# PSUM layout of the layer-0 attention phase rearranged to make room for extra clock-warming matmuls, and more of them in the layer-2 source attention

A Trainium2 kernel in raw Bass, reviewed for correctness before it was run.

## The reference

~~~python
import numpy as np
import jax
import jax.numpy as jnp
def _softmax(x, axis=-1):
    return jax.nn.softmax(x, axis=axis)
def _gelu(x):
    return jax.nn.gelu(x, approximate=True)
def _silu(x):
    return jax.nn.silu(x)
def _sigmoid(x):
    return jax.nn.sigmoid(x)
def _layernorm(x, axis=-1, eps=1e-05):
    m = jnp.mean(x, axis=axis, keepdims=True)
    v = jnp.var(x, axis=axis, keepdims=True)
    return (x - m) / jnp.sqrt(v + eps)
def _scatter_add(tgt, idx, src, axis=0):
    return tgt.at[idx].add(src)
def _segment_sum(src, seg, n):
    return jax.ops.segment_sum(src, seg, n)
kernel_name = 'mk_gnn_preln_d4_gnn_r8_c51b7b'
def setup_inputs(seed: int=0):
    np.random.seed(seed)
    _w = jnp.asarray
    def _rec_inputs():
        import jax
        import jax.numpy as jnp
        _gk = jax.random.key(seed)
        x = -0.0005121 + 1.001 * jax.random.normal(jax.random.fold_in(_gk, 1), (12500, 64), jnp.float32)
        src = jax.random.randint(jax.random.fold_in(_gk, 2), (400000,), 0, 12500, jnp.int32)
        dst = jnp.minimum((12500 * jax.random.uniform(jax.random.fold_in(_gk, 3), (400000,)) ** 2.0).astype(jnp.int32), 99999)
        _o = jnp.argsort(dst, stable=True)
        src = src[_o]
        dst = dst[_o]
        edge_attr_16 = 0.000254156 + 0.999948 * jax.random.normal(jax.random.fold_in(_gk, 11), (400000, 16), jnp.float32)
        edge_attr_64 = -2.25437e-05 + 0.999858 * jax.random.normal(jax.random.fold_in(_gk, 12), (400000, 64), jnp.float32)
        return (x, src, dst, edge_attr_16, edge_attr_64)
    x, src, dst, edge_attr_16, edge_attr_64 = _rec_inputs()
    def _L0_gnn_setup():
        import jax, jax.numpy as jnp
        import numpy as np
        N, E = (6250, 100000)
        NODE_DIM, EDGE_DIM, HEADS = (64, 16, 4)
        C = NODE_DIM // HEADS
        NEG_SLOPE = 0.2
        BN_EPS = 1e-05
        key = jax.random.key(seed)
        ks = jax.random.split(key, 12)
        glorot = lambda k, shape: jax.random.normal(k, shape, jnp.float32) * np.sqrt(2.0 / (shape[0] + shape[-1]))
        return {'x': jax.random.normal(ks[0], (N, NODE_DIM), jnp.float32), 'edge_index': jax.random.randint(ks[1], (2, E), 0, N, jnp.int32), 'edge_attr': jax.random.normal(ks[2], (E, EDGE_DIM), jnp.float32), 'W_l': glorot(ks[3], (NODE_DIM, HEADS * C)), 'b_l': jnp.zeros((HEADS * C,), jnp.float32), 'W_r': glorot(ks[4], (NODE_DIM, HEADS * C)), 'b_r': jnp.zeros((HEADS * C,), jnp.float32), 'W_e': glorot(ks[5], (EDGE_DIM, HEADS * C)), 'att': glorot(ks[6], (HEADS, C)), 'bias': jnp.zeros((HEADS * C,), jnp.float32), 'gamma': jnp.ones((NODE_DIM,), jnp.float32), 'beta': jnp.zeros((NODE_DIM,), jnp.float32)}
    _L0_gnn_all = _L0_gnn_setup()
    _L0_gnn_in = {k: v for k, v in _L0_gnn_all.items() if k in ('W_l', 'b_l', 'W_r', 'b_r', 'W_e', 'att', 'bias', 'gamma', 'beta')}
    del _L0_gnn_all
    def _L1_gnn_setup():
        import jax, jax.numpy as jnp
        import numpy as np
        N_NODES = 12500
        N_EDGES = 200000
        IN_CH = 64
        OUT_CH = 64
        key = jax.random.key(seed)
        ks = jax.random.split(key, 6)
        x = jax.random.normal(ks[0], (N_NODES, IN_CH), dtype=jnp.float32)
        edge_index = jax.random.randint(ks[1], (2, N_EDGES), 0, N_NODES, dtype=jnp.int64)
        W1 = jax.random.normal(ks[2], (2 * IN_CH, OUT_CH), dtype=jnp.float32) * (1.0 / np.sqrt(2 * IN_CH))
        b1 = jnp.zeros((OUT_CH,), dtype=jnp.float32)
        W2 = jax.random.normal(ks[3], (OUT_CH, OUT_CH), dtype=jnp.float32) * (1.0 / np.sqrt(OUT_CH))
        b2 = jnp.zeros((OUT_CH,), dtype=jnp.float32)
        return {'x': x, 'edge_index': edge_index, 'W1': W1, 'b1': b1, 'W2': W2, 'b2': b2}
    _L1_gnn_all = _L1_gnn_setup()
    _L1_gnn_in = {k: v for k, v in _L1_gnn_all.items() if k in ('W1', 'b1', 'W2', 'b2')}
    del _L1_gnn_all
    def _L2_gnn_setup():
        import jax, jax.numpy as jnp
        import numpy as np
        N, E, D, ED = (6250, 100000, 64, 16)
        H1 = 2 * D + ED
        def _forward(x, edge_weights, W_att1, b_att1, W_att2, b_att2, W_lin, b_lin, W_ih, b_ih, W_hh, b_hh, edge_idx):
            num_nodes = x.shape[0]
            src = edge_idx[0]
            dst = edge_idx[1]
            lin_x = x @ W_lin.T + b_lin
            feat = jnp.concatenate([x[src], edge_weights, x[dst]], axis=1)
            h = jax.nn.relu(feat @ W_att1.T + b_att1)
            scores = (h @ W_att2.T + b_att2)[:, 0]
            m = jax.ops.segment_max(scores, src, num_segments=num_nodes)
            e = jnp.exp(scores - m[src])
            denom = jax.ops.segment_sum(e, src, num_segments=num_nodes)
            alpha = e / denom[src]
            msg = jax.ops.segment_sum(alpha[:, None] * lin_x[dst], src, num_segments=num_nodes)
            gi = x @ W_ih.T + b_ih
            gh = msg @ W_hh.T + b_hh
            i_r, i_z, i_n = jnp.split(gi, 3, axis=1)
            h_r, h_z, h_n = jnp.split(gh, 3, axis=1)
            r = jax.nn.sigmoid(i_r + h_r)
            z = jax.nn.sigmoid(i_z + h_z)
            n = jnp.tanh(i_n + r * h_n)
            new_h = (1.0 - z) * n + z * msg
            deg = jax.ops.segment_sum(jnp.ones_like(scores), src, num_segments=num_nodes)
            return jnp.where(deg[:, None] > 0, new_h, x)
        key = jax.random.key(seed)
        ks = jax.random.split(key, 16)
        s = 0.05
        inp = {'x': jax.random.normal(ks[0], (N, D), jnp.float32), 'edge_idx': jax.random.randint(ks[1], (2, E), 0, N, jnp.int64), 'edge_weights': jax.random.normal(ks[2], (E, ED), jnp.float32), 'W_att1': jax.random.normal(ks[3], (H1, H1), jnp.float32) * s, 'b_att1': jnp.zeros((H1,), jnp.float32), 'W_att2': jax.random.normal(ks[4], (1, H1), jnp.float32) * s, 'b_att2': jnp.zeros((1,), jnp.float32), 'W_lin': jax.random.normal(ks[5], (D, D), jnp.float32) * s, 'b_lin': jnp.zeros((D,), jnp.float32), 'W_ih': jax.random.normal(ks[6], (3 * D, D), jnp.float32) * s, 'b_ih': jnp.zeros((3 * D,), jnp.float32), 'W_hh': jax.random.normal(ks[7], (3 * D, D), jnp.float32) * s, 'b_hh': jnp.zeros((3 * D,), jnp.float32)}
        return inp
    _L2_gnn_all = _L2_gnn_setup()
    _L2_gnn_in = {k: v for k, v in _L2_gnn_all.items() if k in ('W_att1', 'b_att1', 'W_att2', 'b_att2', 'W_lin', 'b_lin', 'W_ih', 'b_ih', 'W_hh', 'b_hh')}
    del _L2_gnn_all
    def _L3_gnn_setup():
        import jax, jax.numpy as jnp
        import numpy as np
        LN_EPS = 1e-05
        key = jax.random.key(seed)
        ks = jax.random.split(key, 8)
        N, E, D = (12500, 125000, 64)
        node_feats = jax.random.normal(ks[0], (N, D), dtype=jnp.float32)
        edge_feats = jax.random.normal(ks[1], (E, D), dtype=jnp.float32)
        edge_index = jax.random.randint(ks[2], (2, E), 0, N, dtype=jnp.int64)
        W1 = jax.random.normal(ks[3], (D, 2 * D), dtype=jnp.float32) / np.sqrt(D)
        b1 = jnp.zeros((2 * D,), dtype=jnp.float32)
        ln_g = jnp.ones((2 * D,), dtype=jnp.float32)
        ln_b = jnp.zeros((2 * D,), dtype=jnp.float32)
        W2 = jax.random.normal(ks[4], (2 * D, D), dtype=jnp.float32) / np.sqrt(2 * D)
        b2 = jnp.zeros((D,), dtype=jnp.float32)
        eps = jnp.zeros((1,), dtype=jnp.float32)
        return {'node_feats': node_feats, 'edge_feats': edge_feats, 'W1': W1, 'b1': b1, 'ln_g': ln_g, 'ln_b': ln_b, 'W2': W2, 'b2': b2, 'eps': eps, 'edge_index': edge_index, 'num_nodes': 12500}
    _L3_gnn_all = _L3_gnn_setup()
    _L3_gnn_in = {k: v for k, v in _L3_gnn_all.items() if k in ('W1', 'b1', 'ln_g', 'ln_b', 'W2', 'b2', 'eps')}
    del _L3_gnn_all
    return {'x': x, 'src': src, 'dst': dst, 'edge_attr_16': edge_attr_16, 'edge_attr_64': edge_attr_64, 'L0_gnn_W_l': _L0_gnn_in['W_l'], 'L0_gnn_b_l': _L0_gnn_in['b_l'], 'L0_gnn_W_r': _L0_gnn_in['W_r'], 'L0_gnn_b_r': _L0_gnn_in['b_r'], 'L0_gnn_W_e': _L0_gnn_in['W_e'], 'L0_gnn_att': _L0_gnn_in['att'], 'L0_gnn_bias': _L0_gnn_in['bias'], 'L0_gnn_gamma': _L0_gnn_in['gamma'], 'L0_gnn_beta': _L0_gnn_in['beta'], 'L1_gnn_W1': _L1_gnn_in['W1'], 'L1_gnn_b1': _L1_gnn_in['b1'], 'L1_gnn_W2': _L1_gnn_in['W2'], 'L1_gnn_b2': _L1_gnn_in['b2'], 'L2_gnn_W_att1': _L2_gnn_in['W_att1'], 'L2_gnn_b_att1': _L2_gnn_in['b_att1'], 'L2_gnn_W_att2': _L2_gnn_in['W_att2'], 'L2_gnn_b_att2': _L2_gnn_in['b_att2'], 'L2_gnn_W_lin': _L2_gnn_in['W_lin'], 'L2_gnn_b_lin': _L2_gnn_in['b_lin'], 'L2_gnn_W_ih': _L2_gnn_in['W_ih'], 'L2_gnn_b_ih': _L2_gnn_in['b_ih'], 'L2_gnn_W_hh': _L2_gnn_in['W_hh'], 'L2_gnn_b_hh': _L2_gnn_in['b_hh'], 'L3_gnn_W1': _L3_gnn_in['W1'], 'L3_gnn_b1': _L3_gnn_in['b1'], 'L3_gnn_ln_g': _L3_gnn_in['ln_g'], 'L3_gnn_ln_b': _L3_gnn_in['ln_b'], 'L3_gnn_W2': _L3_gnn_in['W2'], 'L3_gnn_b2': _L3_gnn_in['b2'], 'L3_gnn_eps': _L3_gnn_in['eps']}
def reference(x, src, dst, edge_attr_16, edge_attr_64, L0_gnn_W_l, L0_gnn_b_l, L0_gnn_W_r, L0_gnn_b_r, L0_gnn_W_e, L0_gnn_att, L0_gnn_bias, L0_gnn_gamma, L0_gnn_beta, L1_gnn_W1, L1_gnn_b1, L1_gnn_W2, L1_gnn_b2, L2_gnn_W_att1, L2_gnn_b_att1, L2_gnn_W_att2, L2_gnn_b_att2, L2_gnn_W_lin, L2_gnn_b_lin, L2_gnn_W_ih, L2_gnn_b_ih, L2_gnn_W_hh, L2_gnn_b_hh, L3_gnn_W1, L3_gnn_b1, L3_gnn_ln_g, L3_gnn_ln_b, L3_gnn_W2, L3_gnn_b2, L3_gnn_eps):
    import jax
    import jax.numpy as jnp
    def _L0_gnn_ref(x, edge_index, edge_attr, W_l, b_l, W_r, b_r, W_e, att, bias, gamma, beta):
        import jax, jax.numpy as jnp
        import numpy as np
        N, E = (6250, 100000)
        NODE_DIM, EDGE_DIM, HEADS = (64, 16, 4)
        C = NODE_DIM // HEADS
        NEG_SLOPE = 0.2
        BN_EPS = 1e-05
        src, dst = (edge_index[0], edge_index[1])
        n = x.shape[0]
        xl = (x @ W_l + b_l).reshape(n, HEADS, C)
        xr = (x @ W_r + b_r).reshape(n, HEADS, C)
        e = (edge_attr @ W_e).reshape(-1, HEADS, C)
        g = jax.nn.leaky_relu(xl[src] + xr[dst] + e, NEG_SLOPE)
        logits = jnp.einsum('ehc,hc->eh', g, att)
        amax = jax.ops.segment_max(logits, dst, num_segments=n)
        ex = jnp.exp(logits - amax[dst])
        denom = jax.ops.segment_sum(ex, dst, num_segments=n)
        alpha = ex / (denom[dst] + 1e-16)
        msg = xl[src] * alpha[..., None]
        out = jax.ops.segment_sum(msg, dst, num_segments=n).reshape(n, HEADS * C) + bias
        mean = out.mean(axis=0)
        var = out.var(axis=0)
        out = (out - mean) * jax.lax.rsqrt(var + BN_EPS) * gamma + beta
        return jax.nn.gelu(out + x, approximate=False)
    def _L1_gnn_ref(x, edge_index, W1, b1, W2, b2):
        import jax, jax.numpy as jnp
        import numpy as np
        N_NODES = 12500
        N_EDGES = 200000
        IN_CH = 64
        OUT_CH = 64
        src = edge_index[0]
        dst = edge_index[1]
        x_i = x[dst]
        x_j = x[src]
        edge_features = jnp.concatenate([x_i, x_j - x_i], axis=-1)
        h = jax.nn.relu(edge_features @ W1 + b1)
        edge_messages = h @ W2 + b2
        out = jax.ops.segment_max(edge_messages, dst, num_segments=x.shape[0])
        return jnp.where(jnp.isfinite(out), out, jnp.zeros_like(out))
    def _L2_gnn_ref(x, edge_idx, edge_weights, W_att1, b_att1, W_att2, b_att2, W_lin, b_lin, W_ih, b_ih, W_hh, b_hh):
        import jax, jax.numpy as jnp
        import numpy as np
        N, E, D, ED = (6250, 100000, 64, 16)
        H1 = 2 * D + ED
        def _forward(x, edge_weights, W_att1, b_att1, W_att2, b_att2, W_lin, b_lin, W_ih, b_ih, W_hh, b_hh, edge_idx):
            num_nodes = x.shape[0]
            src = edge_idx[0]
            dst = edge_idx[1]
            lin_x = x @ W_lin.T + b_lin
            feat = jnp.concatenate([x[src], edge_weights, x[dst]], axis=1)
            h = jax.nn.relu(feat @ W_att1.T + b_att1)
            scores = (h @ W_att2.T + b_att2)[:, 0]
            m = jax.ops.segment_max(scores, src, num_segments=num_nodes)
            e = jnp.exp(scores - m[src])
            denom = jax.ops.segment_sum(e, src, num_segments=num_nodes)
            alpha = e / denom[src]
            msg = jax.ops.segment_sum(alpha[:, None] * lin_x[dst], src, num_segments=num_nodes)
            gi = x @ W_ih.T + b_ih
            gh = msg @ W_hh.T + b_hh
            i_r, i_z, i_n = jnp.split(gi, 3, axis=1)
            h_r, h_z, h_n = jnp.split(gh, 3, axis=1)
            r = jax.nn.sigmoid(i_r + h_r)
            z = jax.nn.sigmoid(i_z + h_z)
            n = jnp.tanh(i_n + r * h_n)
            new_h = (1.0 - z) * n + z * msg
            deg = jax.ops.segment_sum(jnp.ones_like(scores), src, num_segments=num_nodes)
            return jnp.where(deg[:, None] > 0, new_h, x)
        return _forward(x, edge_weights, W_att1, b_att1, W_att2, b_att2, W_lin, b_lin, W_ih, b_ih, W_hh, b_hh, edge_idx)
    def _L3_gnn_ref(node_feats, edge_feats, W1, b1, ln_g, ln_b, W2, b2, eps, edge_index, num_nodes):
        import jax, jax.numpy as jnp
        import numpy as np
        LN_EPS = 1e-05
        message = jax.nn.relu(node_feats[edge_index[1]] + edge_feats)
        message_reduce = jax.ops.segment_sum(message, edge_index[0], num_segments=num_nodes)
        h = (1.0 + eps) * node_feats + message_reduce
        x = h @ W1 + b1
        mu = jnp.mean(x, axis=-1, keepdims=True)
        var = jnp.mean(jnp.square(x - mu), axis=-1, keepdims=True)
        x = (x - mu) * jax.lax.rsqrt(var + LN_EPS) * ln_g + ln_b
        x = jax.nn.relu(x)
        return x @ W2 + b2
    edge_index = jnp.stack([src, dst])
    h = jnp.maximum(_layernorm(x, axis=-1), 0.0)
    x = x + _L0_gnn_ref(h, edge_index, edge_attr_16, L0_gnn_W_l, L0_gnn_b_l, L0_gnn_W_r, L0_gnn_b_r, L0_gnn_W_e, L0_gnn_att, L0_gnn_bias, L0_gnn_gamma, L0_gnn_beta)
    h = jnp.maximum(_layernorm(x, axis=-1), 0.0)
    x = x + _L1_gnn_ref(h, edge_index, L1_gnn_W1, L1_gnn_b1, L1_gnn_W2, L1_gnn_b2)
    h = jnp.maximum(_layernorm(x, axis=-1), 0.0)
    x = x + _L2_gnn_ref(h, edge_index, edge_attr_16, L2_gnn_W_att1, L2_gnn_b_att1, L2_gnn_W_att2, L2_gnn_b_att2, L2_gnn_W_lin, L2_gnn_b_lin, L2_gnn_W_ih, L2_gnn_b_ih, L2_gnn_W_hh, L2_gnn_b_hh)
    h = jnp.maximum(_layernorm(x, axis=-1), 0.0)
    x = x + _L3_gnn_ref(h, edge_attr_64, L3_gnn_W1, L3_gnn_b1, L3_gnn_ln_g, L3_gnn_ln_b, L3_gnn_W2, L3_gnn_b2, L3_gnn_eps, edge_index, 12500)
    return x
_drawn_inputs = setup_inputs
def setup_inputs(seed=0):
    import zlib
    import numpy as np
    out = dict(_drawn_inputs(seed))
    spreads = {'L0_gnn_b_l': (0.0, 0.546),
     'L0_gnn_b_r': (0.0, 0.533),
     'L0_gnn_bias': (0.0, 2.0),
     'L0_gnn_gamma': (1.0, 0.2),
     'L0_gnn_beta': (0.0, 0.1),
     'L1_gnn_b1': (0.0, 0.284),
     'L1_gnn_b2': (0.0, 0.1),
     'L2_gnn_b_att1': (0.0, 2.0),
     'L2_gnn_b_lin': (0.0, 0.394),
     'L2_gnn_b_ih': (0.0, 0.345),
     'L2_gnn_b_hh': (0.0, 0.765),
     'L3_gnn_b1': (0.0, 2.0),
     'L3_gnn_ln_g': (1.0, 0.2),
     'L3_gnn_ln_b': (0.0, 0.1),
     'L3_gnn_b2': (0.0, 0.1)}
    factors = {'L2_gnn_W_att1': 8.0, 'L2_gnn_W_att2': 8.0, 'L2_gnn_W_hh': 5.486}
    for name, (base, spread) in spreads.items():
        noise = np.random.default_rng([zlib.crc32(name.encode()), seed]).standard_normal(out[name].shape)
        drawn = base * np.exp(spread * noise) if base else spread * noise
        out[name] = jnp.asarray(drawn.astype(out[name].dtype))
    for name, factor in factors.items():
        out[name] = (out[name] * factor).astype(out[name].dtype)
    return out
~~~

## The kernel before

This version passed the check below.

Parts that the change does not touch are left out, as marked.

~~~python
from contextlib import ExitStack, contextmanager
import numpy as np
import concourse.bass as bass
from concourse import mybir
F32 = mybir.dt.float32
BF16 = mybir.dt.bfloat16
I32 = mybir.dt.int32
I16 = mybir.dt.int16
ALU = mybir.AluOpType
ACT = mybir.ActivationFunctionType
AX = mybir.AxisListType
P = 128
D = 64
DE = 16
T = 4
GE = T * P
SLOTS = 4
ATT = 2 * D + DE
REC = 82
EA16, EA64 = 2, 2 + DE
BIG = 1.0e30
PAD = 2 * GE
LOW = 2.0 ** 99
AHEAD = 8
FAR = 1 << 20
FAR16 = 20000
SORT_T = 5
HEADS = 4
# ... lines 29 to 87 left out
ROWS = {}
# ... lines 89 to 92 left out
def program(nc, x, src, dst, ea16, ea64, rowvec, wtab0, w_e, wtab1, w2, wtab2, watt_e, wgru, bgru, w1, w3, out):
    N, E = x.shape[0], src.shape[0]
    NBLK = -(-N // P)
    NB = NBLK + NBLK % 2
    assert E % (P * SORT_T) == 0 and NB < P and D == x.shape[1]
    NG = (E + NBLK * (GE - 1)) // GE
    NG = -(-NG // AHEAD) * AHEAD
    EPP = E // P
    last_rows = N - P * (NBLK - 1)
    with ExitStack() as top:
        def dram(name, shape, dt=F32):
            return nc.dram_tensor(name, shape, dt).ap()
        def sb_in(ctx, name, shape, dt=F32):
            return ctx.enter_context(nc.sbuf_tensor(name, shape, dt))
        def ps_in(ctx, name, shape, dt=F32):
            return ctx.enter_context(nc.psum_tensor(name, shape, dt))
        held = []
        def sem_in(ctx, name):
            held.append(nc.alloc_semaphore(name))
# ... lines 112 to 139 left out
        X = sb("X", [P, NB, D])
        H = sb("H", [P, NB, D])
# ... lines 142 to 145 left out
        PTW = (NB + 1) * 3 * ATT
        raw = sb("PT", [P, PTW], BF16)
        KEPT = 4 * EPP
# ... lines 149 to 159 left out
        NSTEP = EPP // SORT_T
        ROUNDS = NG // SLOTS
# ... lines 162 to 164 left out
        with phase() as ctx:
# ... lines 166 to 182 left out
            def _(dve):
# ... lines 184 to 192 left out
                dve.tensor_copy(iota_b[:], ii[:]).then_inc(s_cast, 1)
                dve.tensor_copy(identb[:], ident[:]).then_inc(s_cast, 1)
            @block.sync
            def _(sp):
# ... lines 197 to 211 left out
        with phase() as ctx:
            BR = P // 3
            NR = -(-NBLK // BR)
# ... lines 215 to 265 left out
            NSL = -(-NG // 512)
            RUN = min(80, NB * D // REC)
# ... lines 268 to 270 left out
            with nc.Block() as block:
# ... lines 272 to 445 left out
                def _(pe):
                    pe.wait_ge(s_pre, 1)
                    pe.matmul(ps_f[:, 0:P], firstk[:].broadcast_to([P, P]), ident[:], start=True, stop=True).then_inc(s_fr, 1)
                    for i in range(NR):
                        def column_sums(j, u):
# ... lines 451 to 459 left out
                    for i in range(NR):
                        pe.matmul(ps_c[:, 1, BR * i:BR * i + per[i]], below[i][0:K3, EPP - 1:EPP].broadcast_to([K3, P]), pick[0:K3, 0:per[i]],
                                  start=True, stop=True)
                    pe.wait_ge(s_lb, 1)
                    pe.matmul(ps_c[:, 0, :], bound[:, 3:4].broadcast_to([P, P]), ident[:], start=True, stop=True).then_inc(s_ct, 1)
                    pe.wait_ge(s_past, 1)
                    nt = 0
                    for o, w in ((0, None), (1, None), (0, 1)):
                        for c in range(NSL):
# ... lines 469 to 471 left out
                            lhs = ones[:] if w is None else cols[:, 0, 1:2].broadcast_to([P, P])
                            pe.matmul(ps_g[:, nt % 2, 0:b - a], lhs, past[:, o, a:b], start=True, stop=True).then_inc(s_psg, 1)
                    pe.wait_ge(s_tab, 3 * NSL)
                    pe.wait_ge(s_dig, NR)
                    for i in range(NR):
                        def places(j, u):
                            b = j + BR * i
                            pe.wait_ge(s_m2, b + 1)
                            for h, cs in enumerate(halves):
                                at_least(pe, s_place, b * len(halves) - (len(halves) - 1 - h))
                                for x, y in cs:
                                    pe.matmul(ps_all[:, x:y], sub[:], mask[:, u, x:y], start=True, stop=False)
                                    mm = pe.matmul(ps_all[:, x:y], sel[0:K3, bass.ds(j, 1)].broadcast_to([K3, P]), dig[i][0:K3, x:y], start=False, stop=True)
                                mm.then_inc(s_rank[h], 1)
                        by_two(pe, per[i], places)
        ACC = sb("ACC", [P, NB + 1, HEADS * (D // HEADS + 1)])
# ... lines 488 to 530 left out
        def node_tables(layer, weights, width, n_gather, table, fold=False):
            n_pt = width - n_gather
            PT = PT2 if layer == 2 else PT1
            with phase() as ctx:
# ... lines 535 to 538 left out
                rest = sb_in(ctx, f"rest{layer}", [P, n_pt])
                ps_t = ps_in(ctx, f"ps_t{layer}", [P, 2, 512])
                ps_w = ps_in(ctx, f"ps_w{layer}", [P, 2, 512])
                s_w, s_one, s_fold, s_hb, s_t, s_hT, s_mm, s_st, s_p0, s_r, s_p1, s_pt = (sem_in(ctx, f"{n}{layer}") for n in (
                    "weights_landed", "ones_row", "weights_folded", "block_copied", "block_turned", "turned_copied", "rows_ready", "rows_staged",
                    "first_part", "first_rest", "second_part", "rows_kept"))
                s_out = [sem_in(ctx, f"rows_stored{layer}_{k}") for k in range(2)]
                with nc.Block() as block:
# ... lines 547 to 557 left out
                    def _(dve):
# ... lines 559 to 565 left out
                        def keep(b, k, r):
                            dve.wait_ge(s_st, b + 1)
                            part = [PT[:, bass.ds(b, 1), i, 0:n_pt].rearrange("p a d -> p (a d)") for i in range(3)]
                            settle(dve)
                            dve.tensor_copy(part[0], ps_w[:, k, n_gather:width]).then_inc(s_p0, 1)
                            dve.wait_ge(s_p0, b + 1)
                            at_least(dve, s_pt, b)
                            dve.tensor_tensor(rest[:], ps_w[:, k, n_gather:width], part[0], ALU.subtract).then_inc(s_r, 1)
                            dve.wait_ge(s_r, b + 1)
                            settle(dve)
# ... lines 576 to 580 left out
                    def _(pe):
# ... lines 582 to 584 left out
                        def body(b, k, r):
# ... lines 586 to 591 left out
                            at_least(pe, s_pt, b - 1)
                            pe.matmul(ps_w[:, k, 0:width], hT[:, k, :], w[:], start=True, stop=True).then_inc(s_mm, 1)
                        steps(pe, NB, body, 2)
                    @block.scalar
                    def _(act):
                        def body(b, k, r):
# ... lines 598 to 601 left out
                            at_least(act, s_out[k], r * 16)
                            act.copy(staged[:, k, :], ps_w[:, k, 0:n_gather]).then_inc(s_st, 1)
                        steps(act, NB, body, 2)
        def attention(layer, order, table, heads, width, we, n_val):
            R = table.shape[1]
            PT = PT2 if layer == 2 else PT1
            VC = n_val // heads + 1
# ... lines 609 to 612 left out
            with phase() as ctx:
# ... lines 614 to 624 left out
                    rs = sbl("rs", [P, SLOTS, T, REC], I32)
                    key, idx = rs[:, :, :, 0:1], rs[:, :, :, 1:2]
                    ea_in = rs[:].bitcast(F32)[:, :, :, EA16:EA16 + DE]
                    ea = sbl("ea", [P, SLOTS, T, DE])
                    n_loads = 1
                if layer == 0:
                    G, oh, Gv = in_place_of_h(ctx, (f"G{layer}", R), (f"oh{layer}", P), (f"Gv{layer}", R))
                else:
                    G, oh = in_place_of_h(ctx, (f"G{layer}", R), (f"oh{layer}", P))
                    Gv = G
                s_kept = seml("gathered_kept")
                lo = sbl("lo", [P, T])
                ohb = sbl("ohb", [P, 2, T, P], BF16)
                ohN = sbl("ohN", [P, SLOTS, T, P], BF16)
                pen = sbl("pen", [P, SLOTS, T, P], BF16)
                eaT = sbl("eaT", [T * DE, P])
                z = sbl("z", [P, T, width])
                za = sbl("za", [P, T, width]) if layer == 0 else None
                lg = sbl("lg", [P, 2, T, heads])
                lgp = sbl("lgp", [P, T, 2, heads], BF16)
                lgT = sbl("lgT", [2 * heads, T * P], BF16)
                sel = sbl("sel", [2 * heads, heads, P], BF16)
                junk = sbl("junk", [P, 2, T, P], BF16)
                gm = sbl("gm", [P, heads])
                mn = sbl("mn", [P, heads])
                mnp = sbl("mnp", [P, 2, heads], BF16)
                df = sbl("df", [P, heads])
                corr = sbl("corr", [P, 2, heads])
                dd = sbl("dd", [P, T, heads])
                ss = sbl("ss", [P, T, heads])
                V = sbl("V", [P, T, heads, VC])
                M = sbl("M", [P, NB + 1, heads])
                ps_oh = ps_in(ctx, f"ps_oh{layer}", [P, 2 * T, P], BF16)
                ps_ea = ps_in(ctx, f"ps_ea{layer}", [P, 512])
                ps_lT = ps_in(ctx, f"ps_lT{layer}", [P, 2 * T * P], BF16)
                ps_z = ps_in(ctx, f"ps_z{layer}", [P, banks, 512])
                n_lb = min(heads, 2)
                ps_lb = ps_in(ctx, f"ps_lb{layer}", [P, n_lb, T, P])
                ps_m = ps_in(ctx, f"ps_m{layer}", [P, 512])
                ps_a = ps_in(ctx, f"ps_a{layer}", [P, 512])
                zv = [ps_z[:, b, 0:tpb * width].rearrange("p (t c) -> p t c", t=tpb) for b in range(banks)]
                s_w, s_mi, s_eac = seml("ea_weights"), seml("maxima_set"), seml("ea_together")
                s_ld = [seml(f"edges_landed{k}_") for k in range(SLOTS)]
                s_g = [seml(f"gathered{k}_") for k in range(SLOTS)]
                (s_wz, s_lo, s_oh, s_oh32, s_ohT, s_ohN, s_pen, s_eaP, s_eaT, s_z, s_add, s_act, s_mul, s_lg0, s_lg, s_lp0, s_lp, s_lT, s_lTc, s_sel, s_mn, s_df, s_mb, s_corr,
                 s_me, s_d0, s_d, s_p, s_V, s_acc, s_sc, s_done, s_mh, s_ml) = (seml(n) for n in (
                    "ea_weights_zero", "local_key", "onehot", "onehot_32", "onehot_turned", "onehot_nodes", "penalty", "ea_turned", "ea_ready", "edge_rows",
                    "rows_added", "activated", "weighted", "score_sum", "score", "score_high", "score_low", "score_turned", "score_rows", "selector", "new_max", "max_step", "max_stored", "rescale",
                    "edge_max", "score_less_max", "exponent", "weight", "values", "group_sums", "acc_rescaled", "group_done", "max_high", "max_low"))
                s_lb = [seml(f"scores_spread{h}_") for h in range(heads)]
                if layer == 0:
                    filler = scatter_fill(ctx, 2, 0, (1, 3), (2, 0), (1, 0), ROUNDS)
                else:
                    filler = None
                s_gm = [seml(f"group_max{h}_") for h in range(heads)]
                with nc.Block() as block:
                    @block.sync
                    def _(sp):
                        sp.wait_ge(s_wz, 1)
                        for t in range(T):
                            sp.dma_start(w[t * DE:(t + 1) * DE, t, :], we).then_inc(s_w, 16)
                        def body(g, k, r):
                            at_least(sp, s_lo, g - SLOTS + 1)
                            settle(sp)
                            at_least(sp, s_g[k], r * (16 * T))
                            at_least(sp, s_eac if layer else s_eaP, g - SLOTS + 1)
                            settle(sp)
                            if layer == 0:
                                e = sp.value_load(goff[0:1, bass.ds(g, 1)], min_val=0, max_val=E)
                                sp.dma_start(key[:, k, :, 0], keyp[bass.ds(e + 1, GE)].rearrange("(p t) -> p t", p=P)).then_inc(s_ld[k], 16)
                                sp.dma_start(idx[:, k, :, 0], srcp[bass.ds(e, GE)].rearrange("(p t) -> p t", p=P)).then_inc(s_ld[k], 16)
                                sp.dma_start(ea[:, k], eap[bass.ds(e, GE), :].rearrange("(p t) c -> p t c", p=P)).then_inc(s_ld[k], 16)
# ... lines 697 to 725 left out
                    def _(dve):
# ... lines 727 to 803 left out
                        def exponents(g, k, r):
# ... lines 805 to 807 left out
                            dve.tensor_tensor(dd[:].rearrange("p t h -> p (t h)"), lg[:, q].rearrange("p t h -> p (t h)"),
                                              ps_m[:, 0:T * heads], ALU.subtract).then_inc(s_d0, 1)
                            dve.wait_ge(s_d0, g + 1)
                            dve.tensor_scalar(dd[:], dd[:], 1.0, None, ALU.min).then_inc(s_d, 1)
# ... lines 812 to 852 left out
                    def _(pe):
                        pe.wait_ge(s_w, 16 * T)
                        pe.wait_ge(s_sel, 1)
                        def turn(g, k, r):
# ... lines 857 to 859 left out
                            for t in range(T):
                                mm = pe.transpose(ps_oh[:, t, :], ohb[:, q, t, :], identb[:])
                            mm.then_inc(s_ohT, 1)
                            if layer == 0:
# ... lines 864 to 867 left out
                            settle(pe)
                            mm = pe.transpose(ps_ea[0:T * DE, 0:P], ea[:, k], ident[:])
                            mm.then_inc(s_eaP, 1)
                        def turn_scores(g, k, r):
                            pe.wait_ge(s_lp, g + 1)
                            at_least(pe, s_lTc, g)
                            for t in range(T):
                                mm = pe.transpose(ps_lT[0:2 * heads, t * P:(t + 1) * P], lgp[:, t].rearrange("p a h -> p (a h)"), identb[:])
                            mm.then_inc(s_lT, 1)
                        def spread(g, k, r, some):
                            pe.wait_ge(s_lTc, g + 1)
                            for h in some:
                                if h >= n_lb:
                                    pe.wait_ge(s_gm[h - n_lb], g + 1)
                                else:
                                    at_least(pe, s_gm[max(j for j in range(heads) if j % n_lb == h)], g)
                                pe.matmul(ps_lb[:, h % n_lb].rearrange("p t e -> p (t e)"), sel[:, h, :], lgT[:], start=True, stop=True).then_inc(s_lb[h], 1)
                        def feature_rows(g, k, r):
                            pe.wait_ge(s_eaT, g + 1)
                            at_least(pe, s_act if layer else s_add, g)
                            for b in range(banks):
                                pe.matmul(ps_z[:, b, 0:tpb * width], eaT[:], w[:, b * tpb:(b + 1) * tpb, :].rearrange("p t c -> p (t c)"),
                                          start=True, stop=False)
                        def key_rows(g, k, r):
                            blk_g = pe.value_load(blk[0:1, order, bass.ds(g, 1)], min_val=0, max_val=NB)
                            pe.wait_ge(s_ohN, g + 1)
                            for t in range(T):
                                for i in range(3):
                                    mm = pe.matmul(zv[t // tpb][:, t % tpb, :], ohN[:, k, t, :], PT[:, bass.ds(blk_g, 1), i, 0:width].rearrange("p a c -> p (a c)"),
                                                   start=False, stop=(i == 2 and t % tpb == tpb - 1))
                            mm.then_inc(s_z, 1)
                        def edge_maxima(g, k, r):
                            pe.wait_ge(s_mh, g + 1)
                            pe.wait_ge(s_ml, g + 1)
                            at_least(pe, s_d0, g)
                            for t in range(T):
                                for i in range(2):
                                    mm = pe.matmul(ps_m[:, t * heads:(t + 1) * heads], ohN[:, k, t, :], mnp[:, i], start=(i == 0), stop=(i == 1))
                            mm.then_inc(s_me, 1)
                        def node_sums(g, k, r):
                            pe.wait_ge(s_oh32, g + 1)
                            pe.wait_ge(s_V, g + 1)
                            at_least(pe, s_done, g)
                            for t in range(T):
                                mm = pe.matmul(ps_a[:, 0:heads * VC], oh[:, k, t, :], V[:, t].rearrange("p h c -> p (h c)"),
                                               start=(t == 0), stop=(t == T - 1))
                            mm.then_inc(s_acc, 1)
                        def spread_first(g, k, r):
                            spread(g, k, r, range(n_lb))
                        def spread_others(g, k, r):
                            spread(g, k, r, range(n_lb, heads))
                        def body(*at):
                            stage(spread_first, 1, NG, *at)
                            stage(node_sums, 2, NG, *at)
                            stage(feature_rows, -1, NG, *at)
                            stage(turn_scores, 0, NG, *at)
                            stage(spread_others, 1, NG, *at)
                            stage(key_rows, -1, NG, *at)
                            stage(edge_maxima, 1, NG, *at)
                            stage(turn, -2, NG, *at)
                        for ready in (turn, feature_rows, key_rows):
                            ready(0, 0, 0)
                        turn(1, 1, 0)
                        pipeline(pe, NG, body, 2)
                    @block.scalar
                    def _(act):
                        def features(g, k, r):
                            act.wait_ge(s_eaP, g + 1)
                            at_least(act, s_z, g)
                            act.copy(eaT[:], ps_ea[0:T * DE, 0:P]).then_inc(s_eaT, 1)
                        def copies(g, k, r):
                            q = k % 2
                            act.wait_ge(s_ohT, g + 1)
                            at_least(act, s_me, g - SLOTS + 1)
                            act.copy(ohN[:, k], ps_oh[:, 0:T]).then_inc(s_ohN, 1)
                            at_least(act, s_gm[heads - 1], g - SLOTS + 1)
                            act.activation(pen[:, k], ps_oh[:, 0:T], ACT.Copy, bias=-BIG, scale=BIG).then_inc(s_pen, 1)
                            at_least(act, s_acc, g - SLOTS + 1)
                            act.wait_ge(s_oh, g + 1)
                            act.copy(oh[:, k], ohb[:, q]).then_inc(s_oh32, 1)
                        def kept(g, k, r):
                            act.wait_ge(s_g[k], (r + 1) * (16 * T))
                            at_least(act, s_V, g - SLOTS + 1)
                            settle(act)
                            act.copy(Gv[:, k], G[:, k]).then_inc(s_kept, 1)
                        def high_part(g, k, r):
                            q = k % 2
                            if layer:
                                act.wait_ge(s_lg0, g + 1)
                                at_least(act, s_d0, g - 1)
                                act.activation(lg[:, q], ss[:], ACT.Identity, bias=rows[:, ROWS["b_att2"]]).then_inc(s_lg, 1)
                            act.wait_ge(s_lg, g + 1)
# ... lines 960 to 993 left out
        def source_attention():
            U = AHEAD
            R, width, v0 = ATT + D, ATT, ATT
            VC = D + 1
            PT = PT2
            att = rows[:, ROWS["w_att2"]]
            tpb = T // 2
            with phase() as ctx:
# ... lines 1002 to 1024 left out
                M = sbl("M", [P, NB + 1])
                ps_ea = ps_in(ctx, "a_ps_ea", [P, 512])
                ps_z = ps_in(ctx, "a_ps_z", [P, 2, 512])
                ps_lb = ps_in(ctx, "a_ps_lb", [P, GE])
                ps_m = ps_in(ctx, "a_ps_m", [P, 512])
                ps_a = ps_in(ctx, "a_ps_a", [P, 2, 512])
                ps_w = ps_in(ctx, "a_ps_w", [P, 3 * ATT])
                zv = [ps_z[:, b, 0:tpb * width].rearrange("p (t c) -> p t c", t=tpb) for b in range(2)]
                lbv = ps_lb[:].rearrange("n (p t) -> n t p", t=T)
# ... lines 1034 to 1045 left out
                with nc.Block() as block:
# ... lines 1047 to 1085 left out
                    def _(dve):
# ... lines 1087 to 1127 left out
                        def exponents(g, k, r):
# ... lines 1129 to 1131 left out
                            settle(dve)
                            dve.tensor_tensor(dd[:], lg[:], ps_m[:, 0:T], ALU.subtract).then_inc(s_d0, 1)
                            dve.wait_ge(s_d0, g + 1)
                            dve.tensor_scalar(dd[:], dd[:], 70.0, None, ALU.min).then_inc(s_d, 1)
# ... lines 1136 to 1161 left out
                    def _(pe):
                        pe.wait_ge(s_w, 16 * T)
                        def turn(g, k, r):
                            pe.wait_ge(s_eac, g + 1)
                            at_least(pe, s_eaT, g)
                            settle(pe)
                            pe.transpose(ps_ea[0:T * DE, 0:P], ea[:, k % SLOTS], ident[:]).then_inc(s_eaP, 1)
                        def feature_rows(g, k, r):
                            pe.wait_ge(s_eaT, g + 1)
                            at_least(pe, s_act, g)
                            for b in range(2):
                                pe.matmul(ps_z[:, b, 0:tpb * width], eaT[:, k % 2], w[:, b * tpb:(b + 1) * tpb, :].rearrange("p t c -> p (t c)"),
                                          start=True, stop=False)
                        def key_rows(g, k, r):
                            blk_g = pe.value_load(blk[0:1, 1, bass.ds(g, 1)], min_val=0, max_val=NB)
                            pe.wait_ge(s_ohN, g + 1)
                            for t in range(T):
                                for i in range(3):
                                    mm = pe.matmul(zv[t // tpb][:, t % tpb, :], ohN[:, k % SLOTS].rearrange("n (p t) -> n t p", t=T)[:, t, :],
                                                   PT[:, bass.ds(blk_g, 1), i, 0:width].rearrange("p a c -> p (a c)"),
                                                   start=False, stop=(i == 2 and t % tpb == tpb - 1))
                            mm.then_inc(s_z, 1)
                        def spread(g, k, r):
                            pe.wait_ge(s_hi, g + 1)
                            at_least(pe, s_mn, g)
                            for t in range(T):
                                mm = pe.matmul(lbv[:, t, :], hi[:, t:t + 1].broadcast_to([P, P]), identb[:], start=True, stop=True)
                            mm.then_inc(s_lb, 1)
                        def edge_maxima(g, k, r):
                            pe.wait_ge(s_mn, g + 1)
                            at_least(pe, s_d0, g)
                            for t in range(T):
                                mm = pe.matmul(ps_m[:, t:t + 1], ohN[:, k % SLOTS].rearrange("n (p t) -> n t p", t=T)[:, t, :], mn[:],
                                               start=True, stop=True)
                            mm.then_inc(s_me, 1)
                        def node_sums(g, k, r):
                            pe.wait_ge(s_oh, g + 1)
                            at_least(pe, s_done, g - 1)
                            for t in range(T):
                                mm = pe.matmul(ps_a[:, k % 2, 0:VC], oh[:, k % SLOTS, t, :], G[:, k % SLOTS, t, v0:R + 1],
                                               start=(t == 0), stop=(t == T - 1))
                            mm.then_inc(s_acc, 1)
                        def keep_busy(n):
                            for _ in range(n):
                                pe.matmul(ps_w[:], identb[:], PT[:, 0, 0:3, :].rearrange("p s c -> p (s c)"), start=True, stop=True)
                        def body(*at):
                            keep_busy(1)
                            stage(feature_rows, -1, NG, *at, unroll=U)
                            stage(turn, -2, NG, *at, unroll=U)
                            keep_busy(1)
                            stage(spread, 0, NG, *at, unroll=U)
                            stage(key_rows, -1, NG, *at, unroll=U)
                            keep_busy(1)
                            stage(edge_maxima, 0, NG, *at, unroll=U)
                            keep_busy(1)
                            stage(node_sums, 1, NG, *at, unroll=U)
                        turn(0, 0, 0)
                        feature_rows(0, 0, 0)
                        key_rows(0, 0, 0)
                        turn(1, 1, 0)
                        pipeline(pe, NG, body, 1, unroll=U)
                    @block.scalar
                    def _(act):
                        def local_keys(g, k, r):
                            act.wait_ge(s_ld[k], (r + 1) * 16)
                            at_least(act, s_oh, g - U + 1)
                            settle(act)
                            act.copy(lo[:, k], rs[:, k, :, 0])
                            at_least(act, s_out[k], r * 16)
                            settle(act)
                            act.copy(lo16[:, k], rs[:, k, :, 0]).then_inc(s_lo, 1)
                        def features(g, k, r):
                            at_least(act, s_eaP, g - SLOTS + 1)
                            act.copy(ea[:, k % SLOTS], ea_in[:, k]).then_inc(s_eac, 1)
                        def turned(g, k, r):
                            act.wait_ge(s_eaP, g + 1)
                            at_least(act, s_z, g - 1)
                            act.copy(eaT[:, k % 2], ps_ea[0:T * DE, 0:P]).then_inc(s_eaT, 1)
                        def penalty(g, k, r):
                            act.wait_ge(s_ohN, g + 1)
                            at_least(act, s_mn, g - 1)
                            act.activation(pen[:, k % 2], ohN[:, k % SLOTS], ACT.Copy, bias=-LOW, scale=LOW).then_inc(s_pen, 1)
                        def high_part(g, k, r):
                            act.wait_ge(s_sum, g + 1)
                            at_least(act, s_lb, g)
                            act.activation(hi[:], ss[:], ACT.Identity, bias=rows[:, ROWS["b_att2"]]).then_inc(s_hi, 1)
                            at_least(act, s_d0, g)
                            act.activation(lg[:], ss[:], ACT.Identity, bias=rows[:, ROWS["b_att2"]]).then_inc(s_lg, 1)
# ... lines 1250 to 1327 left out
        def segment_max():
            with phase() as ctx:
# ... lines 1330 to 1340 left out
                S = sb_in(ctx, "m_S", [D, 2, GE])
                Sx = sb_in(ctx, "m_Sx", [P, T, D + 1])
                ps_z = ps_in(ctx, "m_ps_z", [P, T, P])
                ps_t = ps_in(ctx, "m_ps_t", [P, GE])
                ps_m = ps_in(ctx, "m_ps_m", [P, GE])
                ps_s = ps_in(ctx, "m_ps_s", [P, T, P])
                ps_a = ps_in(ctx, "m_ps_a", [P, 512])
                (s_w, s_one, s_lol, s_ohL, s_ohN, s_kr, s_z, s_zr, s_tp, s_zT, s_msg, s_scan, s_st, s_Sx,
                 s_acc, s_done) = (sem_in(ctx, "m_" + n) for n in (
# ... lines 1350 to 1354 left out
                N_LOADS = 3
                PT = PT1
                filler = scatter_fill(ctx, 1, 2 * ROUNDS, (1,), (3,), (1,), NSTEP - 2 * ROUNDS)
                with nc.Block() as block:
# ... lines 1359 to 1392 left out
                    def _(dve):
# ... lines 1394 to 1408 left out
                        def scan(g, k, r):
# ... lines 1410 to 1414 left out
                            at_least(dve, s_scan, g)
                            dve.tensor_tensor_scan(S[:, q], flp[:, k], ps_m[0:D, :], 0.0 if first else S[:, 1 - q, GE - 1:GE],
                                                   ALU.add, ALU.max).then_inc(s_scan, 1)
                        def add(g, k, r):
# ... lines 1419 to 1438 left out
                    def _(pe):
# ... lines 1440 to 1447 left out
                        def messages(g, k, r):
                            pe.wait_ge(s_zT, g + 1)
                            at_least(pe, s_scan, g)
                            settle(pe)
                            pe.matmul(ps_m[0:D, :], w[:], zT[:], start=True, stop=True).then_inc(s_msg, 1)
                        def key_rows(g, k, r):
                            blk_g = pe.value_load(blk[0:1, 0, bass.ds(g, 1)], min_val=0, max_val=NB)
                            pe.wait_ge(s_ohN, g + 1)
                            at_least(pe, s_z, g)
                            for t in range(T):
                                for i in range(3):
                                    mm = pe.matmul(ps_z[:, t, 0:D], ohN[:, k % 2].rearrange("n (p t) -> n t p", t=T)[:, t, :], PT[:, bass.ds(blk_g, 1), i, 0:D].rearrange("p a c -> p (a c)"),
                                                   start=(i == 0), stop=(i == 2))
                            mm.then_inc(s_kr, 1)
# ... lines 1462 to 1504 left out
        def segment_sum():
            with phase() as ctx:
                rs = sb_in(ctx, "g_rs", [P, SLOTS, T, REC], I32)
                ea = rs[:].bitcast(F32)[:, :, :, EA64:EA64 + D]
                G = sb_in(ctx, "g_G", [P, SLOTS, T, D])
# ... lines 1510 to 1512 left out
                zr = sb_in(ctx, "g_zr", [P, 2, T, D])
                ps_a = ps_in(ctx, "g_ps_a", [P, 2, 512])
                ps_e = ps_in(ctx, "g_ps_e", [P, 2, 512])
                s_lo, s_oh, s_e, s_z, s_zr, s_acc, s_done = (sem_in(ctx, "g_" + n) for n in (
# ... lines 1517 to 1595 left out
        def finish_gat():
            with phase() as ctx:
# ... lines 1598 to 1605 left out
                O, Q = room[:, 0:NB, 0:D], room[:, 0:NB, D:2 * D]
                OL = room[:, NBLK - 1, 0:D]
                acc = ACC[:, 0:NB, :].rearrange("p b (h c) -> p b h c", h=HEADS)
                C = D // HEADS
                with nc.Block() as block:
# ... lines 1611 to 1644 left out
                    def _(pe):
                        for i in range(2):
                            pe.wait_ge(s_sum, i + 1)
                            pe.matmul(ps[:, i, 0:D], ones[:], small[:, 2 * i], start=True, stop=True).then_inc(s_tot, 1)
                    @block.scalar
                    def _(act):
# ... lines 1651 to 1665 left out
        def finish_gru():
            with phase() as ctx:
# ... lines 1668 to 1682 left out
                with nc.Block() as block:
# ... lines 1684 to 1689 left out
                    def _(dve):
# ... lines 1691 to 1705 left out
                        def before_tanh(b, k, r):
                            dve.wait_ge(s_rz, b + 1)
                            at_least(dve, s_n, b - 1)
                            dve.tensor_tensor(t1[:, k], rz[:, k, 0:D], ps_w[:, k, 3 * D:4 * D], ALU.mult).then_inc(s_t1, 1)
                            dve.wait_ge(s_t1, b + 1)
                            dve.tensor_tensor(t1[:, k], t1[:, k], ps_w[:, k, 2 * D:3 * D], ALU.add).then_inc(s_pre, 1)
                        def blend(b, k, r):
                            dve.wait_ge(s_n, b + 1)
# ... lines 1714 to 1727 left out
                    def _(pe):
                        pe.wait_ge(s_w, 32)
                        def body(b, k, r):
# ... lines 1731 to 1735 left out
                            pe.matmul(ps_w[:, k, 0:4 * D], hmT[:, k], w[:], start=True, stop=False)
                            pe.matmul(ps_w[:, k, 0:4 * D], ones[0:2, :], bias[:], start=False, stop=True).then_inc(s_mm, 1)
                        steps(pe, NB, body, 2)
                    @block.scalar
                    def _(act):
# ... lines 1741 to 1744 left out
                        def gates(b, k, r):
                            act.wait_ge(s_mm, b + 1)
                            at_least(act, s_x, b - 1)
                            act.activation(rz[:, k], ps_w[:, k, 0:2 * D], ACT.Sigmoid).then_inc(s_rz, 1)
                        def candidate(b, k, r):
                            act.wait_ge(s_pre, b + 1)
# ... lines 1751 to 1753 left out
        def finish_gine():
            DD = 2 * D
            with phase() as ctx:
# ... lines 1757 to 1766 left out
                Y = room[:, 0:NB, 0:DD]
# ... lines 1768 to 1770 left out
                with nc.Block() as block:
# ... lines 1772 to 1780 left out
                    def _(dve):
# ... lines 1782 to 1789 left out
                        def keep(b, k, r):
                            dve.wait_ge(s_mm, b + 1)
                            settle(dve)
                            dve.tensor_copy(room[:, bass.ds(b, 1), 0:DD].rearrange("p a d -> p (a d)"), ps_w[:, k, 0:DD]).then_inc(s_y, 1)
                        one_ahead(dve, NB, (hidden, -1), (keep, 0))
                        dve.wait_ge(s_y, NB)
# ... lines 1796 to 1812 left out
                        def add(b, k, r):
                            dve.wait_ge(s_m2, b + 1)
                            xb = X[:, bass.ds(b, 1), :].rearrange("p a d -> p (a d)")
                            dve.tensor_tensor(xb, xb, ps_w[:, k, 0:D], ALU.add).then_inc(s_x, 1)
                        one_ahead(dve, NB, (outputs, -1), (add, 0))
                        dve.wait_ge(s_x, NB)
                        dve.tensor_tensor(X[:], X[:], bcast(rows[:, ROWS["b2_l3"]], 1, NB), ALU.add).then_inc(s_x, 1)
                    @block.tensor
                    def _(pe):
                        pe.wait_ge(s_w, 32)
                        def hidden(b, k, r):
# ... lines 1824 to 1828 left out
                            at_least(pe, s_y, b - 1)
                            pe.matmul(ps_w[:, k, 0:DD], hT[:, k], wa[:], start=True, stop=True).then_inc(s_mm, 1)
                        steps(pe, NB, hidden, 2)
                        pe.wait_ge(s_y, NB)
                        def outputs(b, k, r):
# ... lines 1834 to 1837 left out
                            at_least(pe, s_x, b - 1)
                            pe.matmul(ps_w[:, k, 0:D], yT[:, k], wb[:], start=True, stop=True).then_inc(s_m2, 1)
                        steps(pe, NB, outputs, 2)
                    @block.scalar
# ... lines 1842 to 1917 left out
def kernel(**inputs):
# ... lines 1919 to 1922 left out
    for name, a in laid_out(inputs).items():
        a = np.ascontiguousarray(a)
        arrays[f"in_{name}"] = a
        args[name] = nc.dram_tensor(f"in_{name}", a.shape, mybir.dt.from_np(a.dtype), kind="ExternalInput").ap()
    shape = inputs["x"].shape
    out = nc.dram_tensor("out_x", shape, F32, kind="ExternalOutput").ap()
# ... lines 1929 to 1932 left out
~~~

## The change

The change keeps the tensor engine busy between the short dependent stages of both attention loops, so that its clock stays at the full rate. In `attention` all eight PSUM banks were taken, so the turned edge attributes (`ps_ea`) and the per-edge maxima (`ps_m`) become two column ranges of one bank, `ps_em`. The freed bank, `ps_w`, receives matmul results that nothing reads. `source_attention` already had such a bank and now issues two filler matmuls at each of its four places instead of one.

~~~diff
--- before.py
+++ after.py
@@ -654,14 +654,15 @@
                 ss = sbl("ss", [P, T, heads])
                 V = sbl("V", [P, T, heads, VC])
                 M = sbl("M", [P, NB + 1, heads])
                 ps_oh = ps_in(ctx, f"ps_oh{layer}", [P, 2 * T, P], BF16)
-                ps_ea = ps_in(ctx, f"ps_ea{layer}", [P, 512])
+                ps_em = ps_in(ctx, f"ps_em{layer}", [P, 512])
+                ps_ea, ps_m = ps_em[:, 0:P], ps_em[:, P:2 * P]
+                ps_w = ps_in(ctx, f"ps_unread{layer}", [P, 512])
                 ps_lT = ps_in(ctx, f"ps_lT{layer}", [P, 2 * T * P], BF16)
                 ps_z = ps_in(ctx, f"ps_z{layer}", [P, banks, 512])
                 n_lb = min(heads, 2)
                 ps_lb = ps_in(ctx, f"ps_lb{layer}", [P, n_lb, T, P])
-                ps_m = ps_in(ctx, f"ps_m{layer}", [P, 512])
                 ps_a = ps_in(ctx, f"ps_a{layer}", [P, 512])
                 zv = [ps_z[:, b, 0:tpb * width].rearrange("p (t c) -> p t c", t=tpb) for b in range(banks)]
                 s_w, s_mi, s_eac = seml("ea_weights"), seml("maxima_set"), seml("ea_together")
                 s_ld = [seml(f"edges_landed{k}_") for k in range(SLOTS)]
@@ -915,15 +916,23 @@
                         def spread_first(g, k, r):
                             spread(g, k, r, range(n_lb))
                         def spread_others(g, k, r):
                             spread(g, k, r, range(n_lb, heads))
+                        def keep_busy(n):
+                            for _ in range(n):
+                                pe.matmul(ps_w[:, 0:6 * D], identb[:], PT[:, 0:2, :, :].rearrange("p a s c -> p (a s c)"), start=True, stop=True)
                         def body(*at):
+                            keep_busy(3)
                             stage(spread_first, 1, NG, *at)
+                            keep_busy(3)
                             stage(node_sums, 2, NG, *at)
                             stage(feature_rows, -1, NG, *at)
+                            keep_busy(3)
                             stage(turn_scores, 0, NG, *at)
                             stage(spread_others, 1, NG, *at)
+                            keep_busy(3)
                             stage(key_rows, -1, NG, *at)
+                            keep_busy(3)
                             stage(edge_maxima, 1, NG, *at)
                             stage(turn, -2, NG, *at)
                         for ready in (turn, feature_rows, key_rows):
                             ready(0, 0, 0)
@@ -1204,17 +1213,17 @@
                         def keep_busy(n):
                             for _ in range(n):
                                 pe.matmul(ps_w[:], identb[:], PT[:, 0, 0:3, :].rearrange("p s c -> p (s c)"), start=True, stop=True)
                         def body(*at):
-                            keep_busy(1)
+                            keep_busy(2)
                             stage(feature_rows, -1, NG, *at, unroll=U)
                             stage(turn, -2, NG, *at, unroll=U)
-                            keep_busy(1)
+                            keep_busy(2)
                             stage(spread, 0, NG, *at, unroll=U)
                             stage(key_rows, -1, NG, *at, unroll=U)
-                            keep_busy(1)
+                            keep_busy(2)
                             stage(edge_maxima, 0, NG, *at, unroll=U)
-                            keep_busy(1)
+                            keep_busy(2)
                             stage(node_sums, 1, NG, *at, unroll=U)
                         turn(0, 0, 0)
                         feature_rows(0, 0, 0)
                         key_rows(0, 0, 0)
~~~

## The check

The check is the build for the chip, then a run in the instruction-level simulator with its race detector on. The run must end, and the outputs must be finite and agree with the reference within bounds. The ways it can end:

A. it passes
B. a data race: two accesses to the same memory (SBUF, PSUM or DRAM) that nothing orders, a PSUM bank conflict among them
C. a semaphore race: a wait that different increments can meet, or an increment or clear that is not ordered with a wait and can change what the wait sees
D. deadlock or hang: instructions wait on each other for ever, whether the build finds the cycle, the simulator stops, or the run times out
E. NaN or inf turns up in an output or on the way
F. wrong values: finite, but they differ from the reference by more than the check allows
G. a read of memory that was never written or still holds another tile's data, or an access out of bounds
H. the build refuses the kernel: no space, an operand or instruction that the hardware rules do not allow, or a check of the builder such as low-precision accumulation
I. the chip stops the program with an error

## The review, before the run

**Least trusted: the shared bank `ps_em`.** Before the change, `ps_ea` and `ps_m` each had a bank. Now PE writes both ranges, ACT reads columns 0:128 (`act.copy(eaT[:], ps_ea[0:T * DE, 0:P])`), and DVE reads columns 128:144 (`ps_m[:, 0:T * heads]`). The Trainium skill's PSUM page says two engines must not access one bank and 32-partition quadrant at the same time, even at different columns, and that this includes two reads. The transpose writes partitions 0:64 and the DVE read covers 0:128, so quadrants 0 and 1 are common.

PE order in body i, taking the stage number as a lag, is `spread_first(i-1)`, `node_sums(i-2)`, `feature_rows(i+1)`, `turn_scores(i)`, `spread_others(i-1)`, `key_rows(i+1)`, `edge_maxima(i-1)`, `turn(i+2)`.

- ACT read of `ps_ea` against PE write of `ps_m`: `features(i+2)` must finish before `feature_rows(i+2)` passes `pe.wait_ge(s_eaT, g + 1)`. That comes before `edge_maxima(i)` in body i+1. Ordered.
- DVE read of `ps_m` against the next write of `ps_m`: `at_least(pe, s_d0, g)` in `edge_maxima`. Ordered.
- DVE read of `ps_m` for i-1 against `turn(i+2)` writing `ps_ea`: `edge_maxima(i-1)` raises `s_me`, DVE starts the subtract, and PE goes straight on to `turn(i+2)`. No shown line of `turn` waits on `s_d0`, and the diff adds no wait. The old-data guard for `ps_ea` would concern `s_eaT`, which is ACT's.
- The only possible cover is indirect. `turn(i+2)` needs the one-hot for i+2, which DVE makes. If DVE makes it after `exponents(i-1)`, the order follows from that. If it comes earlier, as a pipeline that wants PE not to stall would have it, nothing orders the pair. That DVE body is not shown.
- For ACT's `features(i+2)` read against DVE's subtract for i-1, one step later, no shown line orders the two either; the stages of the ACT body are not shown.

Four bf16 transposes into `ps_oh` precede the `ps_ea` transpose. They separate the accesses by some time but not by a semaphore. With about 880 groups, a late DVE will meet the transpose.

The surrounding code suggests that banks matter here. Every small PSUM tensor of this phase is padded to a whole bank. In `node_tables`, DVE's `keep` waits for `s_st`, ACT's copy of other columns in the same bank, though the matmul's own semaphore would suffice for the data.

**Accumulation bits.** The `start` of a transpose or of another `t` clears bits over the bank. The two matmuls of each `ps_m` group are adjacent on PE and the transpose is outside them, so no partial sum is lost.

**Bank count, layer 0.** `ps_oh` 1, `ps_em` 1, `ps_w` 1, `ps_lT` 1, `ps_z` 1, `ps_lb` 2, `ps_a` 1 make 8. It fits if `banks` is 1, which the old layout also needed.

**Shapes.** `PT[:, 0:2, :, :]` gives 2·3·64 = 384 columns if `PT1` has a last dimension of D, matching `ps_w[:, 0:6 * D]`. `PT2` would give 864, but layer 2 appears to have its own function. Slices of the `ps_ea` and `ps_m` views stay inside 128 columns.

**Uninitialised reads.** `node_tables` fills blocks 0 and 1 of `PT` in an earlier phase, and `identb` is set at the start. `ps_w` is never read.

**Semaphores.** The filler matmuls carry no increments, so all counts are unchanged. In the last body, fillers follow the final `node_sums`, but they read persistent tensors. The next phase's PE work follows them in program order.

**`source_attention`.** Four more matmuls per body go to a bank that only PE touches, in PE order. Safe.

**Numerics.** No value that reaches the output changes. Deadlock is unlikely because no wait was added.

A 0.37, B 0.55, C 0.01, D 0.01, E 0.01, F 0.01, G 0.01, H 0.02, I 0.01

Forecast: B

## The result

The version failed with a data race.

~~~text
PsumBankConflict: PSUM bank conflict (core 0): DVE READ(ps_em0) and the earlier PE WRITE(ps_em0) both use PSUM bank 1, partitions 0-31, and nothing orders them: the earlier instruction is PE instruction #2374 and engine DVE is only synchronized with PE instructions through #2369. Two engines may not access one 2048-byte PSUM bank within the same 32-partition quadrant at the same time, reads included and whether or not their bytes overlap (here partitions 0-63 on PE and 0-127 on DVE): the bank is one single-ported RAM per partition and the hardware does not arbitrate. On trn2 the NEFF runs to completion and NRT reports TRAINIUM_NC_ERROR_TYPE_PSUM_COLLISION (NRT_EXEC_COMPLETED_WITH_ERR, code 1004), a colliding read can return corrupted data and a colliding Activation or DVE write is mostly dropped; measured for every pairing of a PE write, an Activation read or write and a DVE read or write in one block, clean across quadrants and across banks. Order the two with a semaphore wait, or put them on different banks. (neuron-cc's scheduler fences such pairs, in a pass concourse does not run; Tile serializes the accesses to each PSUM bank.)
Prior Instruction I-3686 :  PE Matmult out=[dt.float32@ps_em0_set:[[512, 64], [1, 128]]] in=[dt.float32@ident_set:[[128, 128], [1, 128]], dt.float32@ea0_set+192:[[256, 128], [1, 64]]] start_tensor_calc=True stop_tensor_calc=True is_transpose=True tile_size=(128, 64) tile_position=(0, 0)  update:S[ea_turned0]++1
Current Instruction I-2417 : DVE TensorTensor wait:S[edge_max0]>=1 out=[dt.float32@dd0_set:[[16, 128], [1, 16]]] in=[dt.float32@lg0_set:[[32, 128], [1, 16]], dt.float32@ps_em0_set+128:[[512, 128], [1, 16]]] op=AluOpType.subtract  update:S[score_less_max0]++1
~~~

## Why

**The fault.** The change puts two unrelated results in one PSUM bank:

`ps_em = ps_in(ctx, f"ps_em{layer}", [P, 512])`
`ps_ea, ps_m = ps_em[:, 0:P], ps_em[:, P:2 * P]`

The waits of the phase were written for separate banks. The ones shown for these two tensors each protect one tensor's own bytes: `edge_maxima` has `at_least(pe, s_d0, g)` before it overwrites `ps_m`, and `feature_rows` has `pe.wait_ge(s_eaT, g + 1)` for the copied `ps_ea`. No shown line makes a write of `ps_ea` wait for DVE's read of `ps_m`, and the tool confirms that nothing orders the two.

**How the message comes about.** The PE body ends with

`stage(edge_maxima, 1, NG, *at)`
`stage(turn, -2, NG, *at)`

so body i runs `edge_maxima(i-1)` and then `turn(i+2)`. The DVE instruction carries `wait:S[edge_max0]>=1`, which is met by group 0, computed in body 1. The `turn` that follows it there is `turn(3)`. The transpose reads `ea0_set+192`. A slot of `ea` holds T * DE = 64 elements, so 192 is slot 3, which agrees.

The instruction numbers agree too. DVE is synchronized with PE through #2369. If that is the last `edge_maxima` matmul, the four `ps_oh` transposes are #2370 to #2373 and the transpose into `ps_em0` is #2374, the instruction named. This count assumes that waits take no numbers.

After raising `s_me`, PE goes on to `turn(3)` while DVE is free to start its subtract. PE writes partitions 0-63 at columns 0 to 127. DVE reads partitions 0-127 from column 128. No byte is shared, but the bank and quadrant are, and the checker reports partitions 0-31 first. Neither access waits for the other, so the pair is unordered in either direction.

**Repair (not run).** Before the transpose into `ps_ea` in `turn`, add

`at_least(pe, s_d0, g - 2)`

In body g-2 the preceding maxima belong to group g-3, and the subtract of group g-3 brings `s_d0` to g-2. For `turn(3)` this is 1. For groups 0 to 2 the count is at most zero, which needs no wait if `at_least` skips such counts; its definition is not shown.

The wait also orders ACT's read of `ps_ea` against DVE's reads. `features(g)` waits for `turn(g)`, so it follows the subtract of group g-3. The subtract of group g-2 waits for `edge_maxima(g-2)`. In body g-1 that stands after `feature_rows(g)`, which waits for ACT's copy. The wait is therefore a real ordering and not only a way to quiet the check.

The alternative is to give `ps_m` its own bank again and drop `ps_w` with its fillers from `attention`. That is the layout of the version that passed.

The `keep_busy` calls carry no increments and write only `ps_w`. They matter to this report because `ps_w` took the bank. The doubled calls in `source_attention` are not involved in this report.

**Not settled.** The DVE body is left out, so whether the new wait could close a cycle or how much it stalls PE is open. Only the first conflict is reported; whether the ACT and DVE reads would be reported next is unknown.

## On a chip

It could do harm on a chip. The Trainium skill's page "PSUM — Partial Sum Buffer" says that the hardware does not arbitrate such accesses: the run ends with status 1004 and colliding reads mostly return wrong data, which here would enter `dd` and the softmax weights. Whether the short DVE read actually overlaps the transpose in time depends on timing that no run shows.

## The review in hindsight

The review was right and named the exact pair: "DVE read of `ps_m` for i-1 against `turn(i+2)` writing `ps_ea`". The deciding step was to write out the PE order with its lags and ask which wait covers each pair of accesses to the bank, not only each pair to the same columns. With i = 1 its pair is group 0 against `turn(3)`, the pair in the report.

One detail was weaker. It said that with about 880 groups "a late DVE will meet the transpose". The report does not rest on a late DVE or on many groups: it names missing synchronization and comes at the first group's subtract.

The possible indirect cover, through the one-hot made by DVE, was rightly left open, since that body is left out. The report shows that no such cover holds here.

## What to carry to other kernels

When two PSUM tensors are merged into one bank, list every engine that touches either one and find a semaphore wait for each pair of accesses from different engines, two reads included. Waits written for separate banks may protect no more than bytes; the rule is per bank and 32-partition quadrant, so disjoint columns do not help. Look first where one engine signals a reader and then goes straight on to write the other tensor.
